# A change to a kernel

A Trainium2 kernel in Tile for eight cores. Each change is traced through the code before it is run; then its result is given, and at the end why.

## The inputs

From the reference program:

~~~python
kernel_name = 'mk_xattn_ffn_d1_seqx_r4_d8befa'
~~~

The reference program's inputs, by name, type and shape, before any split over the cores:

~~~text
x: bfloat16 [8, 256, 512]
ctx_2048: bfloat16 [8, 256, 512]
L0_xattn_time_decay: bfloat16 [512]
L0_xattn_time_first: bfloat16 [512]
L0_ffn_gate_w: bfloat16 [8, 512]
L0_ffn_w1: bfloat16 [8, 512, 2048]
L0_ffn_b1: bfloat16 [8, 2048]
L0_ffn_w2: bfloat16 [8, 2048, 512]
L0_ffn_b2: bfloat16 [8, 512]
~~~

## The kernel

This version passes the check below.

~~~python
import concourse.bass as bass
import concourse.tile as tile
from concourse import mybir
from concourse.masks import make_identity
from concourse.libnrt import get_dma_mask_from_physical, logical_to_physical_core_id, PhysicalAddress
F32 = mybir.dt.float32
BF16 = mybir.dt.bfloat16
F16 = mybir.dt.float16
U32 = mybir.dt.uint32
ACT = mybir.ActivationFunctionType
ALU = mybir.AluOpType
AX = mybir.AxisListType
EPS = 1e-5
UMAX = 75.0
SHIFT = 38.0
PRE = 4
W1_CHUNKS = [[(4, 4), (8, 4), (12, 4)]] * 2
TINY = 1e-12
N_ENG = 8
PIECES = [(0, 0, 256), (1, 256, 256), (0, 256, 256), (1, 0, 128), (1, 128, 128)]
AREAS = [(0, 0, 256, (0,)), (1, 256, 256, (1,)), (0, 256, 256, (2,)), (1, 0, 256, (3, 4))]
def input_shard_spec():
    m = ("core_a", "core_b", "hbm")
    return {"x": (m, None, None), "ctx_2048": (m, None, None)}
def _engines(mask, n):
    bits = [e for e in range(16) if mask >> e & 1][:n]
    assert len(bits) == n
    return sum(1 << e for e in bits)
class Pinned:
    def __init__(self, tc, eng):
        self.tc, self.eng = tc, eng
    def __getattr__(self, name):
        f = getattr(self.eng, name)
        return lambda *a, **k: self.tc.keep_in_program_order(f(*a, **k))
def kernel(tc, ins, outs):
    nc = tc.nc
    x, ctx = ins["x"], ins["ctx_2048"]
    td, tf = ins["L0_xattn_time_decay"], ins["L0_xattn_time_first"]
    gw, w1, b1 = ins["L0_ffn_gate_w"], ins["L0_ffn_w1"], ins["L0_ffn_b1"]
    w2, b2 = ins["L0_ffn_w2"], ins["L0_ffn_b2"]
    out = outs[0]
    with tc.sbuf_pool(name="sb", bufs=1) as sb, tc.sbuf_pool(name="wk", bufs=2) as wk:
        every = sb.tile([1, 8, 8], F32, name="every")
        gat = [sb.tile([128, 8, n], BF16, name=f"gat{i}") for i, (_, _, n, _) in enumerate(AREAS)]
        with tc.collective(
            replica_groups=[list(range(8))],
            shared_outs=[every[:], *[t[:] for t in gat]],
            sems=8,
        ) as cc:
            body(tc, nc, cc, sb, wk, every, gat, x, ctx, td, tf, gw, w1, b1, w2, b2, out)
def body(tc, nc, cc, sb, wk, every, gat, x, ctx, td, tf, gw, w1, b1, w2, b2, out):
    P = 128
    xt = sb.tile([P, 2, 512], BF16, name="xt")
    vt = sb.tile([P, 2, 512], BF16, name="vt")
    tdu = sb.tile([8, P], BF16, name="tdu")
    gwt = sb.tile([8, 512], BF16, name="gwt")
    b1t = sb.tile([P, P], BF16, name="b1t")
    pre = [sb.tile([P, 8, 4, 2 * P], BF16, name=f"pre{i}", tag=f"pre{i}") for i in range(2)]
    xv = x[0].rearrange("(p a) c -> p a c", p=P)
    nc.sync.dma_start(out=xt[:, 0], in_=xv[:, 0])
    nc.scalar.dma_start(out=xt[:, 1], in_=xv[:, 1])
    nc.scalar.preload_act_table_set("natural_log_exp_and_others")
    nc.sync.dma_start(out=tdu[0:4, :], in_=td.rearrange("(g p) -> g p", p=P))
    nc.scalar.dma_start(out=tdu[4:8, :], in_=tf.rearrange("(g p) -> g p", p=P))
    nc.sync.dma_start(out=vt[:], in_=ctx[0].rearrange("(p a) c -> p a c", p=P))
    nc.sync.dma_start(out=gwt[:], in_=gw[:, :])
    nc.sync.dma_start(out=b1t[:], in_=b1.rearrange("e (f p) -> (e f) p", p=P))
    def load_pre(i, e0, n):
        return nc.sync.dma_start(
            out=pre[i][:, e0 : e0 + n],
            in_=w1[e0 : e0 + n, :, i * 2 * P : (i + 1) * 2 * P].rearrange("e (kc p) f -> p e kc f", p=P),
        )
    for e in range(0, 8, 2):
        load_pre(0, e, 2)
    for e in range(0, 6, 2):
        load_pre(1, e, 2)
    V, S, G_, T = (Pinned(tc, e) for e in (nc.vector, nc.scalar, nc.gpsimd, nc.tensor))
    idb = sb.tile([P, P], BF16, name="idb")
    make_identity(nc, idb[:])
    b2r = sb.tile([P, 2, 512], BF16, name="b2r")
    G_.memset(b2r[:], 0.0)
    idh = sb.tile([P, P], F16, name="idh")
    V.tensor_copy(idh[:], idb[:])
    eps = sb.tile([P, 1], F32, name="eps")
    V.memset(eps[:], EPS)
    ones = sb.tile([P, P], BF16, name="ones")
    V.memset(ones[:], 1.0)
    h_tok = sb.tile([P, 2, 512], F32, name="h_tok")
    hnT = sb.tile([P, 4, 256], BF16, name="hnT")
    L = sb.tile([P, 2, 8], F32, name="L")
    b1T = sb.tile([P, P], F32, name="b1T")
    sel = sb.tile([1, 8], U32, name="sel")
    with tc.psum_pool(name="ps1", bufs=1) as ps1:
        AB = sb.tile([P, 4, 2, 130], BF16, name="AB")
        G_.memset(AB[:, :, 1, 0:1], TINY)
        st = sb.tile([P, 2, 6], F32, name="st")
        mv = sb.tile([P, 2, 2], F32, name="mv")
        rstd = sb.tile([P, 2], F32, name="rstd")
        xn = sb.tile([P, 2, 512], F16, name="xn")
        xT = ps1.tile([P, 4, 256], BF16, name="xT", tag="xT")
        vT = [ps1.tile([P, 2, 256], BF16, name=f"vT{i}", tag=t) for i, t in enumerate(("vT", "hK1"))]
        xS = sb.tile([P, 4, 256], BF16, name="xS")
        vS = sb.tile([P, 4, 256], BF16, name="vS")
        tdT = ps1.tile([P, 8], BF16, name="tdT", tag="hL")
        for a in range(2):
            for g in range(4):
                T.transpose(xT[:, g, a * P : (a + 1) * P], xt[:, a, g * P : (g + 1) * P], idb[:])
        T.transpose(tdT[:], tdu[:], idb[0:8, 0:8])
        def v_in(i):
            for g in range(2):
                for a in range(2):
                    c = (2 * i + g) * P
                    T.transpose(vT[i][:, g, a * P : (a + 1) * P], vt[:, a, c : c + P], idb[:])
        def norm(a, g):
            c = slice(g * 256, g * 256 + 256)
            V.tensor_scalar(
                xn[:, a, c], xt[:, a, c], mv[:, a, 0:1], rstd[:, a : a + 1], ALU.subtract, ALU.mult
            )
        kT = [ps1.tile([P, 256], F16, name=f"kT{g}", tag=f"kT{g}")[:] for g in range(2)]
        k23 = ps1.tile([P, 2, 256], F16, name="k23", tag="hK0")
        kT.extend((k23[:, 0], k23[:, 1]))
        def k_in(g, a):
            T.transpose(kT[g][:, a * P : (a + 1) * P], xn[:, a, g * P : (g + 1) * P], idh[:])
        par = sb.tile([P, 4], F32, name="par")
        eu = sb.tile([P, 4], F32, name="eu")
        ed = sb.tile([P, 4], F32, name="ed")
        dec = sb.tile([P, 4], F32, name="dec")
        dec2 = sb.tile([P, 4], F32, name="dec2")
        for a in range(2):
            V.bn_stats(st[:, a], xt[:, a])
            if a == 1:
                V.tensor_scalar(par[:], tdT[:, 4:8], -UMAX, UMAX, ALU.max, ALU.min)
                S.activation(dec[:], ed[:], ACT.Exp, scale=-1.0)
                S.activation(eu[:], par[:], ACT.Exp)
            V.bn_aggr(mv[:, a], st[:, a])
            S.activation(rstd[:, a : a + 1], mv[:, a, 1:2], ACT.Ln, bias=eps[:])
            S.activation(ed[:], tdT[:, 0:4], ACT.Exp) if a == 0 else S.activation(dec2[:], ed[:], ACT.Exp, scale=-2.0)
            S.activation(rstd[:, a : a + 1], rstd[:, a : a + 1], ACT.Exp, scale=-0.5)
        v_in(0)
        norm(0, 0)
        k_in(0, 0)
        k_in(1, 0)
        norm(0, 1)
        norm(1, 0)
        k_in(2, 0)
        k_in(3, 0)
        k_in(0, 1)
        k_in(1, 1)
        v_in(1)
        nmr = sb.tile([P, 1], F32, name="nmr")
        V.scalar_tensor_tensor(nmr[:], mv[:, 1, 0:1], -1.0, rstd[:, 1:2], ALU.mult, ALU.mult)
        V.tensor_copy(xS[:, 0:2], xT[:, 0:2])
        ru = sb.tile([P, 4], F32, name="ru")
        D = sb.tile([P, 4, P], BF16, name="D")
        DD = sb.tile([P, 4, P], BF16, name="DD")
        def diag(m, w, g, n):
            G_.affine_select(
                out=m[:, g : g + n], in_=w[:, g : g + n].unsqueeze(2).to_broadcast([P, n, P]),
                compare_op=ALU.is_equal, fill=0.0, base=0, pattern=[[0, n], [-1, P]], channel_multiplier=1,
            )
        diag(DD, dec, 0, 2)
        G_.tensor_scalar(ru[:], par[:], 0.0, None, ALU.max)
        diag(D, eu, 0, 2)
        diag(DD, dec, 2, 2)
        diag(D, eu, 2, 2)
        S.copy(vS[:, 0:2], vT[0][:])
        S.activation(
            xn[:, 1, 256:512], xt[:, 1, 256:512], ACT.Identity, bias=nmr[:], scale=rstd[:, 1:2]
        )
        yT = sb.tile([P, 4, 256], BF16, name="yT")
        gT = sb.tile([P, 4, 16], BF16, name="gT")
        st2 = sb.tile([P, 2, 2, 6], F32, name="st2")
        M = sb.tile([P, 4], F32, name="M")
        bia = sb.tile([P, 4], F32, name="bia")
        F1 = sb.tile([P, 4, 256], BF16, name="F1")
        t1 = sb.tile([P, 4, 256], BF16, name="t1")
        r = sb.tile([P, 4, 256], BF16, name="r")
        lden = sb.tile([P, 4, 256], F32, name="lden", tag="lden")
        def k_max(g):
            V.reduce_max(M[:, g : g + 1], kT[g], axis=AX.X, negate=True)
        def k_bias(g, n=1):
            V.scalar_tensor_tensor(
                bia[:, g : g + n], M[:, g : g + n], SHIFT, ru[:, g : g + n], ALU.add, ALU.subtract
            )
        def k_exp(g):
            S.activation(F1[:, g], kT[g], ACT.Exp, bias=bia[:, g : g + 1])
            G_.tensor_tensor(t1[:, g], F1[:, g], vS[:, g], ALU.mult)
        def pair(g, i, src):
            T.matmul(cP[g][:, i], DD[:, g], src[:, g, 0:P], start=True, stop=False)
            T.matmul(cP[g][:, i], idb[:], src[:, g, P : 2 * P], start=False, stop=True)
        def scan(g, i):
            V.tensor_tensor_scan(
                AB[:, g, i, 1 : P + 1], dec2[:, g : g + 1].to_broadcast([P, P]), cP[g][:, i], 0.0, ALU.mult, ALU.add
            )
        def ahead(dst, g, src):
            T.matmul(dst[:], D[:, g], src[:, g], start=True, stop=False)
            T.matmul(dst[:, P : 2 * P], idb[:], src[:, g, 0:P], start=False, stop=False)
        def rest(dst, g, i):
            T.matmul(dst[:, 0:P], idb[:], AB[:, g, i, 0:P], start=False, stop=False)
            T.matmul(dst[:, P : 2 * P], DD[:, g], AB[:, g, i, 0:P], start=False, stop=True)
        dn, nm = [None] * 4, [None] * 4
        def den0(g):
            dn[g] = ps1.tile([P, 256], F32, name=f"den{g}", tag=("hL", "hK1", "hK1", "hL")[g])
            ahead(dn[g], g, F1)
        def den1(g):
            rest(dn[g], g, 1)
            S.activation(lden[:, g], dn[g][:], ACT.Ln)
        def inv(g):
            S.activation(r[:, g], lden[:, g], ACT.Exp, scale=-1.0)
        def num0(g):
            nm[g] = ps1.tile([P, 256], F32, name=f"num{g}", tag=("m1", "vT")[g % 2])
            ahead(nm[g], g, t1)
        def num1(g):
            rest(nm[g], g, 0)
        def y(g):
            V.tensor_tensor(yT[:, g], nm[g][:], r[:, g], ALU.mult)
        def logit(src, g, first=False, last=False, halves=(0, 1)):
            for a in halves:
                T.matmul(
                    ST[:, a], src[:, g, a * P : (a + 1) * P], gT[:, g],
                    start=(first and a == 0), stop=(last and a == 1),
                )
        def h_add(g, halves=(0, 1)):
            for a in halves:
                T.matmul(
                    (hK, hX)[g // 2][a][:, g % 2 * P : (g % 2 + 1) * P],
                    yT[:, g, a * P : (a + 1) * P], idb[:], start=False, stop=(g % 2 == 1),
                )
        def x_part(i, a, tag):
            h = ps1.tile([P, 256], F32, name=f"h{i}{a}", tag=f"{tag}{a}")
            T.matmul(h[:], idb[:], xt[:, a, i * 256 : (i + 1) * 256], start=True, stop=False)
            return h
        def early(n, tag):
            e = ps1.tile([P, n], F32, name="early", tag=tag)
            T.matmul(e[:], idb[:], xt[:, 0, 0:n], start=True, stop=True)
        early(256, "hL")
        k_in(2, 1)
        k_in(3, 1)
        gP = ps1.tile([P, 4, 8], BF16, name="gP", tag="m1")
        for g in range(4):
            T.transpose(gP[:, g], gwt[:, g * P : (g + 1) * P], idb[0:8, 0:8])
        early(128, "hL")
        gTb = sb.tile([P, 4, 8], BF16, name="gTb")
        k_max(0)
        k_bias(0)
        k_max(1)
        k_bias(1)
        V.reduce_max(M[:, 2:4], k23[:], axis=AX.X, negate=True)
        k_bias(2, 2)
        cP = [ps1.tile([P, 2, P], F32, name=f"cP{g}", tag=f"kT{g}") for g in range(2)]
        k_exp(0)
        k_exp(1)
        S.copy(gTb[:], gP[:])
        S.copy(vS[:, 2:4], vT[1][:])
        k_exp(2)
        k_exp(3)
        gm = ps1.tile([P, 8], F32, name="gm", tag="m1")
        gmS = sb.tile([P, 1, 8], F32, name="gmS")
        g32 = sb.tile([P, 4, 8], F32, name="g32")
        pair(0, 1, F1)
        den0(0)
        pair(1, 1, F1)
        scan(0, 1)
        for g in range(4):
            T.matmul(gm[:], ones[:], gTb[:, g], start=(g == 0), stop=(g == 3))
        S.mul(gmS[:, 0], gm[:], 1.0 / 512)
        pair(0, 0, t1)
        scan(1, 1)
        den0(1)
        scan(0, 0)
        den1(0)
        pair(1, 0, t1)
        den1(1)
        G_.tensor_scalar(AB[:, :, 0, 0:1], vS[:, :, 0:1], TINY, None, ALU.mult)
        scan(1, 0)
        cP.extend(ps1.tile([P, 2, P], F32, name=f"cP{g}", tag=f"kT{g - 2}") for g in range(2, 4))
        pair(2, 1, F1)
        num0(0)
        num1(0)
        pair(3, 1, F1)
        scan(2, 1)
        inv(0)
        inv(1)
        num0(1)
        num1(1)
        scan(3, 1)
        den0(2)
        den1(2)
        pair(2, 0, t1)
        y(0)
        scan(2, 0)
        den0(3)
        den1(3)
        pair(3, 0, t1)
        inv(2)
        inv(3)
        y(1)
        scan(3, 0)
        G_.tensor_tensor(g32[:], gTb[:], gmS[:].to_broadcast([P, 4, 8]), ALU.subtract)
        G_.tensor_copy(gT[:, :, 0:8], g32[:])
        G_.tensor_tensor(gT[:, :, 8:16], g32[:], gT[:, :, 0:8], ALU.subtract)
        num0(2)
        num1(2)
        hK, hX = [x_part(0, 0, "hK"), x_part(0, 1, "hK")], []
        h_add(0)
        num0(3)
        num1(3)
        h_add(1)
        hX.extend(x_part(1, a, "kT") for a in range(2))
        S.copy(xS[:, 2:4], xT[:, 2:4])
        n3 = nm[3]
        V.bn_stats(st2[:, 0, 0], hK[0][:])
        y(2)
        ST = ps1.tile([P, 2, 16], F32, name="ST", tag="hL")
        for g in range(2):
            logit(xS, g, first=(g == 0))
            logit(yT, g)
        h_add(2)
        for a in range(2):
            c = slice(a * P, (a + 1) * P)
            V.tensor_tensor(yT[:, 3, c], n3[:, c], r[:, 3, c], ALU.mult)
            h_add(3, (a,))
        V.bn_stats(st2[:, 1, 0], hK[1][:])
        S.copy(h_tok[:, 0, 0:256], hK[0][:])
        for g in range(2, 4):
            logit(xS, g)
            logit(yT, g, last=(g == 3))
        for a in range(2):
            V.bn_stats(st2[:, a, 1], hX[a][:])
        warm = ps1.tile([P, 256], F32, name="warm", tag="xT")
        b1P = ps1.tile([P, P], BF16, name="b1P", tag="vT")
        T.transpose(b1P[:], b1t[:], idb[:])
        mv2 = sb.tile([P, 2, 2], F32, name="mv2")
        rs2 = sb.tile([P, 2], F32, name="rs2")
        stS = sb.tile([P, 2, 16], F32, name="stS")
        S.copy(stS[:], ST[:])
        S.copy(h_tok[:, 0, 256:512], hX[0][:])
        S.copy(b1T[:], b1P[:])
        Lr = sb.tile([P, 2, 8], F32, name="Lr")
        G_.tensor_tensor(Lr[:], stS[:, :, 0:8], stS[:, :, 8:16], ALU.add)
        for a in range(2):
            V.bn_aggr(mv2[:, a], st2[:, a])
        S.activation(rs2[:], mv2[:, :, 1], ACT.Ln, bias=eps[:])
        S.activation(rs2[:], rs2[:], ACT.Exp, scale=-0.5)
        ls = ps1.tile([1, 8], F32, name="ls", tag="m1")
        for a in range(2):
            T.matmul(ls[:], rs2[:, a : a + 1], Lr[:, a], start=(a == 0), stop=(a == 1))
        for a in range(2):
            G_.tensor_scalar(L[:, a], Lr[:, a], rs2[:, a : a + 1], None, ALU.mult)
        hn = sb.tile([P, 2, 512], BF16, name="hn")
        def hn_part(c):
            V.tensor_scalar(
                hn[:, 0, c * 256 : (c + 1) * 256], h_tok[:, 0, c * 256 : (c + 1) * 256], mv2[:, 0, 0:1], rs2[:, 0:1],
                ALU.subtract, ALU.mult,
            )
        nmr2 = sb.tile([P, 1], F32, name="nmr2")
        V.scalar_tensor_tensor(nmr2[:], mv2[:, 1, 0:1], -1.0, rs2[:, 1:2], ALU.mult, ALU.mult)
        mine = sb.tile([1, 8], F32, name="mine")
        sent = V.tensor_copy(mine[:], ls[:])
        tc.add_manual_dep(
            load_pre(1, 6, 2).ins, sent.ins.name,
            mybir.DependencyInfo(mybir.DependencyClass.Sync, mybir.DependencyReason.DATA),
            reason="the logits go first",
        )
        for c in range(2):
            hn_part(c)
            S.activation(
                hn[:, 1, c * 256 : (c + 1) * 256], (hK, hX)[c][1][:], ACT.Identity, bias=nmr2[:], scale=rs2[:, 1:2]
            )
        inc = cc.remote_dma_broadcast_einops(
            every[:], mine[:], remote_sem=cc.sems[0], repeat="R p f -> S p R f", local_sem=cc.sems[6]
        )
        cc.wait_inc(
            cc.sems[6], nc.gpsimd.remote_dma_broadcast_local_sem_inc,
            acquire_for_writing=[mine[:]], block_collective=True,
        )
        cc.wait_inc(cc.sems[0], inc, acquire=[every[:]])
        hnP = [ps1.tile([P, 2, 256], BF16, name=f"hnP{i}", tag=t) for i, t in enumerate(("vT", "m1"))]
        def touch(i, e, n=96):
            T.matmul(warm[:, 0:n], idb[:], pre[i][:, e, 0, 0:n], start=True, stop=True)
        for e in range(0, 8, 2):
            touch(0, e)
        for i in range(2):
            for a in range(2):
                for g in range(2):
                    c = (2 * i + g) * P
                    T.transpose(hnP[i][:, g, a * P : (a + 1) * P], hn[:, a, c : c + P], idb[:])
        for e in range(0, 6, 2):
            touch(1, e, 128)
        S.copy(hnT[:, 0:2], hnP[0][:])
        for c in range(2):
            S.copy(h_tok[:, 1, c * 256 : (c + 1) * 256], (hK, hX)[c][1][:])
        S.preload_act_table_set("gelu_apprx_tanh_and_others")
        tot = sb.tile([1, 8], F32, name="tot")
        V.reduce_sum(tot[:], every[:].rearrange("p s e -> p e s"), axis=AX.X)
        top = sb.tile([1, 8], F32, name="top")
        V.max(top[:], tot[:])
        V.max_index(sel[:], top[:], tot[:])
        V.tensor_copy(hnT[:, 2:4], hnP[1][:])
        w1s = [
            [sb.tile([P, 4, n * P], BF16, name=f"w1s{k}{c}") for c, (_, n) in enumerate(W1_CHUNKS[k])]
            for k in range(2)
        ]
        w2s = [sb.tile([P, 16, 512], BF16, name=f"w2s{k}") for k in range(2)]
        es, ep, ev = [], [], []
        def load_w1(k, c):
            f0, n = W1_CHUNKS[k][c]
            nc.sync.dma_start(
                out=w1s[k][c][:],
                in_=w1[bass.ds(es[k], 1), :, f0 * P : (f0 + n) * P].rearrange(
                    "o (kc p) f -> p (o kc) f", p=P
                ),
            )
        def load_w2(k, c):
            nc.sync.dma_start(
                out=w2s[k][:, c * 4 : (c + 1) * 4],
                in_=w2[bass.ds(es[k], 1), c * 512 : (c + 1) * 512, :].rearrange(
                    "o (f p) d -> p (o f) d", p=P
                ),
            )
        def experts(engine):
            _, v = nc.values_load_multi_w_load_instructions(
                sel[0:1, 0:2], engines=[engine], min_val=0, max_val=7,
                skip_runtime_bounds_check_because="max_index over 8 values is below 8",
            )
            return v
        es.extend(experts(mybir.EngineType.SP))
        for c in range(2):
            load_w1(0, c)
        for k in range(2):
            nc.sync.dma_start(out=b2r[0:P:32, k], in_=b2[bass.ds(es[k], 1), :].to_broadcast([4, 512]))
        load_w1(0, 2)
        for c in range(len(W1_CHUNKS[1])):
            load_w1(1, c)
        b2s = sb.tile([P, 2, 512], BF16, name="b2s")
        for c in range(4):
            load_w2(0, c)
        for c in range(4):
            load_w2(1, c)
        ev.extend(experts(mybir.EngineType.DVE))
        b1sel = sb.tile([P, 2, 16], F32, name="b1sel")
        for k in range(2):
            nc.vector.tensor_copy(b1sel[:, k], b1T[:, bass.ds(ev[k] * 16, 16)])
        dl = sb.tile([P, 2, 1], F32, name="dl")
        nc.vector.tensor_copy(dl[:], L[:, :, bass.ds(ev[0], 1)])
        nc.vector.tensor_tensor(dl[:], dl[:], L[:, :, bass.ds(ev[1], 1)], ALU.subtract)
        rw = sb.tile([P, 2, 2], F32, name="rw")
        G = [sb.tile([P, 16, 256], BF16, name=f"G{k}") for k in range(2)]
        SA = [sb.tile([P, 4, 4, 2, P], BF16, name=f"SA{k}") for k in range(2)]
        SB = [sb.tile([P, 4, 4, 2, 256], BF16, name=f"SB{k}", tag=f"pre{k}") for k in range(2)]
        acc = h_tok
        blocks = []
        tags = ("hK0", "hK1", "kT0", "kT1", "hL", "vT", "m1", "xT")
        def mm1(k, ft):
            n = len(blocks)
            ps = ps1.tile([P, 256], F32, name="hps", tag=tags[4 + n % 4 if n < 12 else (n - 12) % 8])
            blocks.append((k, ft))
            for kc in range(4):
                if ft < PRE:
                    w = pre[ft // 2][:, bass.ds(ep[k], 1), kc, ft % 2 * P : (ft % 2 + 1) * P].rearrange(
                        "p o f -> p (o f)"
                    )
                else:
                    c = max(i for i, (f0, _) in enumerate(W1_CHUNKS[k]) if f0 <= ft)
                    f = ft - W1_CHUNKS[k][c][0]
                    w = w1s[k][c][:, kc, f * P : (f + 1) * P]
                T.matmul(ps[:], w, hnT[:, kc], start=(kc == 0), stop=(kc == 3))
            nc.scalar.activation(
                G[k][:, ft], ps[:], ACT.Gelu_apprx_tanh, bias=b1sel[:, k, ft : ft + 1]
            )
        def A(k, a, i):
            return G[k].rearrange("p (c i j) t -> p c i j t", i=2, j=2)[:, :, i, :, a * P : (a + 1) * P]
        def B(k, i, c):
            return w2s[k].rearrange("p (c i j) d -> p c i j d", i=2, j=2)[:, :, i, :, c * 256 : (c + 1) * 256]
        def sa(k, i, eng, c=slice(0, 4)):
            x, y, op = (
                (A(k, 1, 0), A(k, 1, 1), ALU.add),
                (SA[k][:, 0], A(k, 0, 0), ALU.subtract),
                (A(k, 0, 0), A(k, 1, 0), ALU.subtract),
                (A(k, 0, 1), SA[k][:, 1], ALU.subtract),
            )[i - 1]
            eng.tensor_tensor(SA[k][:, i - 1, c], x[:, c], y[:, c], op)
        W = [w2s[k].rearrange("p (c i j) (h d) -> p c i h j d", i=2, j=2, h=2) for k in range(2)]
        def sums_b(k, c, steps=(0, 1, 2)):
            if 0 in steps:
                V.tensor_tensor(SB[k][:, 0:2, c], W[k][:, c, :, 1], W[k][:, c, 0], ALU.subtract)
            if 1 in steps:
                V.tensor_tensor(SB[k][:, 2, c], W[k][:, c, 1, 1], SB[k][:, 0, c], ALU.subtract)
            if 2 in steps:
                V.tensor_tensor(SB[k][:, 3, c], W[k][:, c, 1, 0], SB[k][:, 2, c], ALU.subtract)
        banks = {}
        free = list(tags[4:] + tags[:4])
        def pr(k, i):
            if (k, i) not in banks:
                free.append(free.pop(0))
                banks[k, i] = ps1.tile([P, 256], F32, name=f"pr{k}{i}", tag=free[-1])
            return banks[k, i]
        def prod(k, i, cs=range(4), cols=slice(0, 256), dst=None):
            dst = pr(k, i) if dst is None else dst
            l, r = {
                1: (A(k, 0, 0), B(k, 0, 0)),
                2: (A(k, 0, 1), B(k, 1, 0)),
                5: (SA[k][:, 0], SB[k][:, 0]),
                6: (SA[k][:, 1], SB[k][:, 2]),
                7: (SA[k][:, 2], SB[k][:, 1]),
                3: (SA[k][:, 3], B(k, 1, 1)),
                4: (A(k, 1, 1), SB[k][:, 3]),
            }[i]
            for c in cs:
                for f in range(2):
                    T.matmul(
                        dst[:], l[:, c, f], r[:, c, f, cols], start=(c == 0 and f == 0), stop=(c == 3 and f == 1)
                    )
        def part(a, c0, n=256):
            return acc[:, a, c0 : c0 + n]
        def add(k, src, a, c0, o=None):
            dst = part(a, c0, src.shape[-1])
            V.scalar_tensor_tensor(dst if o is None else o, src, rw[:, k, a : a + 1], dst, ALU.mult, ALU.add)
        def far(src, scale=None):
            t = wk.tile([P, 256], F32, name="far", tag="far", bufs=4)
            if scale is None:
                S.copy(t[:], src)
            else:
                S.activation(t[:], src, ACT.Copy, scale=scale)
            return t[:]
        def add_far(k, src, a, c0):
            G_.tensor_tensor(part(a, c0), part(a, c0), far(src, rw[:, k, a : a + 1]), ALU.add)
        p1 = [sb.tile([P, 256], F32, name=f"p1{k}") for k in range(2)]
        u2 = [sb.tile([P, 256], F32, name=f"u2{k}") for k in range(2)]
        u3 = [sb.tile([P, 256], F32, name=f"u3{k}") for k in range(2)]
        ov = out.rearrange("r (p a) c -> a p r c", a=2)
        o_area = [sb.tile([P, n], BF16, name=f"o{j}") for j, (_, _, n, _) in enumerate(AREAS)]
        def final(i, src):
            a, c0, n = PIECES[i]
            j = next(j for j, q in enumerate(AREAS) if i in q[3])
            a0, d0 = AREAS[j][1:3]
            o = o_area[j][:, c0 - a0 : c0 - a0 + n]
            add(1, src, a, c0, o)
            for arm in tc.SwitchCoreId([mybir.EngineType.Pool, mybir.EngineType.SP, mybir.EngineType.Activation]):
                rank = arm.logical % 8
                if rank == 0:
                    if i != AREAS[j][3][-1]:
                        continue
                    for q in AREAS[j][3]:
                        cc.wait_inc(cc.sems[1 + q], 7 * N_ENG, acquire=[gat[j][:]])
                    nc.scalar.dma_start(out=ov[a, :, 0, a0 : a0 + d0], in_=o_area[j][:])
                    nc.sync.dma_start(out=ov[a, :, 1:8, a0 : a0 + d0], in_=gat[j][:, 1:8])
                else:
                    me = int(arm) % 128
                    to = logical_to_physical_core_id(arm.logical - rank, arm.node_id_4, trn_type="TRN2")
                    pa = PhysicalAddress.from_phys(to, node_id=arm.node_id_4)
                    cc.remote_dma(
                        gat[j][:, rank, c0 - a0 : c0 - a0 + n],
                        o,
                        remote_sem=cc.sems[1 + i],
                        local_sem=cc.sems[7],
                        pid=pa.pnc,
                        routing_id=pa.rid,
                        dma_engine_mask=_engines(get_dma_mask_from_physical(me, to), N_ENG),
                    )
                    cc.wait_inc(cc.sems[7], N_ENG, acquire_for_writing=[o], block_collective=i == len(PIECES) - 1)
        ep.extend(experts(mybir.EngineType.PE))
        for i in range(2):
            for k in range(2):
                for ft in range(2 * i, 2 * i + 2):
                    mm1(k, ft)
        TH = sb.tile([P, 4, 2, P], BF16, name="TH")
        SW = sb.tile([P, 4, 2, 256], BF16, name="SW")
        cm = sb.tile([P, 4, 256], F32, name="cm", tag="lden")
        q1 = sb.tile([P, 256], F32, name="q1")
        v2, v3, v4 = (sb.tile([P, 256], F32, name=f"v{i}") for i in (2, 3, 4))
        hb = [[hnT[:, 2 * k : 2 * k + 2, j * P : (j + 1) * P] for j in range(2)] for k in range(2)]
        wa = [[w1s[0][0][:, 2 * k : 2 * k + 2, i * 256 : (i + 1) * 256] for k in range(2)] for i in range(2)]
        for i, x, y in ((0, hb[0][1], hb[0][0]), (2, hb[1][1], hb[0][1]), (1, hb[1][1], TH[:, 0]), (3, hb[1][0], TH[:, 1])):
            V.tensor_tensor(TH[:, i], x, y, ALU.subtract)
        for i, x, y, op in (
            (0, wa[1][0], wa[1][1], ALU.add),
            (1, SW[:, 0], wa[0][0], ALU.subtract),
            (2, wa[0][0], wa[1][0], ALU.subtract),
            (3, wa[0][1], SW[:, 1], ALU.subtract),
        ):
            V.tensor_tensor(SW[:, i], x, y, op)
        px = {}
        def xprod(i):
            l, r = {
                1: (wa[0][0], hb[0][0]),
                2: (wa[0][1], hb[1][0]),
                5: (SW[:, 0], TH[:, 0]),
                6: (SW[:, 1], TH[:, 1]),
                7: (SW[:, 2], TH[:, 2]),
                3: (SW[:, 3], hb[1][1]),
                4: (wa[1][1], TH[:, 3]),
            }[i]
            p = ps1.tile([P, 256], F32, name=f"px{i}", tag=tags[len(px) % 4])
            px[i] = p[:]
            for f in range(2):
                for kc in range(2):
                    c = slice(f * P, (f + 1) * P)
                    T.matmul(p[:, c], l[:, kc, c], r[:, kc], start=(kc == 0), stop=(kc == 1))
        def xsum(i, j, x, y):
            fb = "p (f t) -> p f t"
            V.tensor_tensor(
                cm[:, 2 * i : 2 * i + 2, j * P : (j + 1) * P], x.rearrange(fb, f=2), y[:].rearrange(fb, f=2), ALU.add
            )
        nc.scalar.activation(rw[:, 0, :], dl[:, :, 0], ACT.Tanh, scale=0.5)
        nc.scalar.activation(rw[:, 1, :], dl[:, :, 0], ACT.Tanh, scale=-0.5)
        V.tensor_scalar(rw[:], rw[:], 0.5, 0.5, ALU.mult, ALU.add)
        def late_gelu(f):
            nc.scalar.activation(G[0][:, 4 + f], cm[:, f], ACT.Gelu_apprx_tanh, bias=b1sel[:, 0, 4 + f : 5 + f])
        xprod(1)
        S.copy(q1[:], px[1])
        xprod(2)
        xsum(0, 0, px[2], q1)
        xprod(6)
        V.tensor_tensor(v2[:], px[6], q1[:], ALU.add)
        xprod(7)
        V.tensor_tensor(v3[:], px[7], v2[:], ALU.add)
        V.stream_shuffle(
            b2s.rearrange("p k c -> p (k c)").bitcast(U32), b2r.rearrange("p k c -> p (k c)").bitcast(U32), [0] * 32
        )
        mm1(0, 8)
        xprod(5)
        V.tensor_tensor(v4[:], px[5], v2[:], ALU.add)
        xsum(1, 1, px[5], v3)
        xprod(3)
        xsum(0, 1, px[3], v4)
        mm1(0, 9)
        xprod(4)
        xsum(1, 0, px[4], v3)
        for ft in range(10, 16):
            mm1(0, ft)
            if ft < 14:
                late_gelu(ft - 10)
        db2 = sb.tile([P, 512], BF16, name="db2")
        V.tensor_tensor(db2[:], b2s[:, 0], b2s[:, 1], ALU.subtract)
        for i in (1, 3, 2, 4):
            sa(0, i, G_, 0)
        G_.tensor_tensor(acc[:], acc[:], b2s[:, 1:2].to_broadcast([P, 2, 512]), ALU.add)
        for i in (1, 3, 2, 4):
            sa(0, i, G_, 2)
        for a in range(2):
            V.scalar_tensor_tensor(acc[:, a], db2[:], rw[:, 0, a : a + 1], acc[:, a], ALU.mult, ALU.add)
        for c in (1, 3):
            for i in (1, 3, 2, 4):
                sa(0, i, V, c)
        for i in (1, 3, 2, 4):
            sa(1, i, G_, 0)
        for ft in range(PRE, 16):
            mm1(1, ft)
            if ft % 4 == 3:
                for i in (1, 3, 2, 4):
                    sa(1, i, V if ft < 8 else G_, ft // 4)
                if ft == 7:
                    sums_b(0, 0, (0, 1))
        for c in range(1, 4):
            sums_b(0, c, (0,))
            sums_b(0, c - 1, (2,))
            sums_b(0, c, (1,))
        prod(0, 1, range(3))
        prod(0, 2, range(3))
        prod(0, 1, (3,))
        prod(0, 2, (3,))
        S.copy(p1[0][:], pr(0, 1)[:])
        add_far(0, pr(0, 1)[:], 0, 0)
        add_far(0, pr(0, 2)[:], 0, 0)
        sums_b(1, 0, (0,))
        sums_b(0, 3, (2,))
        sums_b(1, 0, (1,))
        prod(0, 5)
        add_far(0, pr(0, 5)[:], 0, 256)
        add_far(0, pr(0, 5)[:], 1, 256)
        prod(0, 6)
        V.tensor_tensor(u2[0][:], pr(0, 6)[:], p1[0][:], ALU.add)
        prod(0, 7)
        add_far(0, u2[0][:], 0, 256)
        sums_b(1, 1, (0,))
        sums_b(1, 0, (2,))
        sums_b(1, 1, (1,))
        V.tensor_tensor(u3[0][:], pr(0, 7)[:], u2[0][:], ALU.add)
        prod(0, 3)
        add_far(0, pr(0, 3)[:], 0, 256)
        prod(1, 1, range(3))
        prod(1, 2, range(3))
        sums_b(1, 2, (0,))
        sums_b(1, 1, (2,))
        sums_b(1, 2, (1,))
        prod(1, 1, (3,))
        prod(1, 2, (3,))
        S.copy(p1[1][:], pr(1, 1)[:])
        add_far(0, u3[0][:], 1, 256)
        add_far(0, u3[0][:], 1, 0)
        sums_b(1, 3, (0,))
        sums_b(1, 2, (2,))
        sums_b(1, 3, (1,))
        add(1, pr(1, 1)[:], 0, 0)
        final(0, pr(1, 2)[:])
        prod(1, 5)
        add(1, pr(1, 5)[:], 1, 256)
        add_far(1, pr(1, 5)[:], 0, 256)
        prod(1, 6)
        V.tensor_tensor(u2[1][:], pr(1, 6)[:], p1[1][:], ALU.add)
        add_far(1, u2[1][:], 1, 0)
        prod(1, 7)
        add(1, u2[1][:], 1, 256)
        final(1, pr(1, 7)[:])
        sums_b(1, 3, (2,))
        add(1, u2[1][:], 0, 256)
        prod(1, 3)
        final(2, pr(1, 3)[:])
        add(1, pr(1, 7)[:], 1, 0)
        prod(0, 4)
        add(0, pr(0, 4)[:], 1, 0)
        for i in range(2):
            free.append(free.pop(0))
            last = ps1.tile([P, P], F32, name=f"last{i}", tag=free[-1])
            prod(1, 4, cols=slice(i * P, (i + 1) * P), dst=last)
            final(3 + i, last[:])
~~~

## The check

Each version is built for the chip and then run in the instruction-level simulator with its race detector on. The run must end, and the outputs must be finite and agree with the reference within bounds. A version can fail by a data race, a semaphore race, a deadlock, NaN or inf, wrong values, a read of memory that it has not written, or a refusal by the build. The simulator fills memory that was never written with NaN and refuses most reads of bytes that still belong to an earlier tile. Tile gives a tile its slot at its first write; tiles of one tag take their slots in the order in which the code first writes them, while other ready work may be reordered; a deadlock over slots is found when the kernel is built. The race detector takes semaphore waits and drains, with what follows from them, as order. Queue order serves between TensorE's matmuls and transposes, except in the row-tile case below; on another engine it does not order a compute instruction's write after an earlier compute instruction's read, whatever the distance. It also counts as data races, when nothing orders them, two engines on one PSUM bank and 32-partition quadrant, reads included; two matmuls from different row tiles of one tiling mode into one bank and quadrant; and two Pool instructions in which different Q7 cores both read or both write the same 16 partitions, the cores being counted from each operand's start partition. A wait on an engine's compute instruction covers its earlier compute instructions. Most reads of SBUF or PSUM bytes last written under another tensor's name are refused, padding included.

## Change 1, to the kernel above

~~~diff
--- before.py
+++ after.py
@@ -185,12 +185,15 @@
         def k_exp(g):
             S.activation(F1[:, g], kT[g], ACT.Exp, bias=bia[:, g : g + 1])
             G_.tensor_tensor(t1[:, g], F1[:, g], vS[:, g], ALU.mult)
+        cP = {}
+        cT = {(0, 1): "kT0", (1, 1): "kT1", (0, 0): "vT", (1, 0): "kT0", (2, 1): "kT1", (3, 1): "hK0", (2, 0): "kT0", (3, 0): "kT1"}
         def pair(g, i, src):
-            T.matmul(cP[g][:, i], DD[:, g], src[:, g, 0:P], start=True, stop=False)
-            T.matmul(cP[g][:, i], idb[:], src[:, g, P : 2 * P], start=False, stop=True)
+            cP[g, i] = ps1.tile([P, P], F32, name=f"cP{g}{i}", tag=cT[g, i])
+            T.matmul(cP[g, i][:], DD[:, g], src[:, g, 0:P], start=True, stop=False)
+            T.matmul(cP[g, i][:], idb[:], src[:, g, P : 2 * P], start=False, stop=True)
         def scan(g, i):
             V.tensor_tensor_scan(
-                AB[:, g, i, 1 : P + 1], dec2[:, g : g + 1].to_broadcast([P, P]), cP[g][:, i], 0.0, ALU.mult, ALU.add
+                AB[:, g, i, 1 : P + 1], dec2[:, g : g + 1].to_broadcast([P, P]), cP[g, i][:], 0.0, ALU.mult, ALU.add
             )
         def ahead(dst, g, src):
             T.matmul(dst[:], D[:, g], src[:, g], start=True, stop=False)
@@ -246,49 +249,47 @@
         k_max(1)
         k_bias(1)
         V.reduce_max(M[:, 2:4], k23[:], axis=AX.X, negate=True)
-        k_bias(2, 2)
-        cP = [ps1.tile([P, 2, P], F32, name=f"cP{g}", tag=f"kT{g}") for g in range(2)]
         k_exp(0)
         k_exp(1)
         S.copy(gTb[:], gP[:])
+        pair(0, 1, F1)
+        scan(0, 1)
+        k_bias(2, 2)
         S.copy(vS[:, 2:4], vT[1][:])
+        G_.tensor_scalar(AB[:, :, 0, 0:1], vS[:, :, 0:1], TINY, None, ALU.mult)
         k_exp(2)
         k_exp(3)
         gm = ps1.tile([P, 8], F32, name="gm", tag="m1")
         gmS = sb.tile([P, 1, 8], F32, name="gmS")
         g32 = sb.tile([P, 4, 8], F32, name="g32")
-        pair(0, 1, F1)
         den0(0)
         pair(1, 1, F1)
-        scan(0, 1)
+        scan(1, 1)
+        pair(0, 0, t1)
+        scan(0, 0)
         for g in range(4):
             T.matmul(gm[:], ones[:], gTb[:, g], start=(g == 0), stop=(g == 3))
         S.mul(gmS[:, 0], gm[:], 1.0 / 512)
-        pair(0, 0, t1)
-        scan(1, 1)
+        den1(0)
         den0(1)
-        scan(0, 0)
-        den1(0)
         pair(1, 0, t1)
         den1(1)
-        G_.tensor_scalar(AB[:, :, 0, 0:1], vS[:, :, 0:1], TINY, None, ALU.mult)
         scan(1, 0)
-        cP.extend(ps1.tile([P, 2, P], F32, name=f"cP{g}", tag=f"kT{g - 2}") for g in range(2, 4))
+        num0(0)
         pair(2, 1, F1)
-        num0(0)
         num1(0)
-        pair(3, 1, F1)
         scan(2, 1)
         inv(0)
         inv(1)
+        pair(3, 1, F1)
+        scan(3, 1)
         num0(1)
         num1(1)
-        scan(3, 1)
-        den0(2)
-        den1(2)
         pair(2, 0, t1)
         y(0)
         scan(2, 0)
+        den0(2)
+        den1(2)
         den0(3)
         den1(3)
         pair(3, 0, t1)
@@ -309,8 +310,8 @@
         hX.extend(x_part(1, a, "kT") for a in range(2))
         S.copy(xS[:, 2:4], xT[:, 2:4])
         n3 = nm[3]
+        y(2)
         V.bn_stats(st2[:, 0, 0], hK[0][:])
-        y(2)
         ST = ps1.tile([P, 2, 16], F32, name="ST", tag="hL")
         for g in range(2):
             logit(xS, g, first=(g == 0))
~~~

### Trace

1. The diff, hunk by hunk.
 - `cP` becomes a dict. `cT` gives each of eight `pair` products its own `[P, P]` F32 tile (512 B per partition) under tags kT0, kT1, vT or hK0. `pair` creates the tile; `scan` reads `cP[g, i][:]`.
 - `k_bias(2, 2)` moves after `scan(0, 1)`; `pair(0, 1, F1)` moves up; the Pool write of `AB[:, :, 0, 0:1]` moves before `k_exp(2)`; scans, pairs, `den` and `num` calls are reordered; both lists of `cP` tiles go.
 - `y(2)` moves ahead of `V.bn_stats(st2[:, 0, 0], hK[0][:])`.

2. Names and keys. `pair` is called with (0,1), (1,1), (0,0), (1,0), (2,1), (3,1), (2,0), (3,0): eight calls, and all eight keys are in `cT`. Every `scan(g, i)` comes after its `pair(g, i)`. The old `cP[g][:, i]` and the new `cP[g, i][:]` are both [128, 128] F32 in PSUM, so the scan operand stays legal. No remaining line uses `cP.extend`.

3. Tag kT0, order of first writes: kT[0], cP01, cP10, cP20, hX[0]. Does each predecessor's last reader come earlier on its queue? kT[0] is read by `k_max(0)` and `k_exp(0)`, both before `pair(0, 1)`. cP01 is read by `scan(0, 1)`, before `pair(1, 0)`. cP10 is read by `scan(1, 0)`, before `pair(2, 0)`. cP20 is read by `scan(2, 0)`, before `x_part(1, 0, "kT")`. No cycle here.

4. Tag kT1: kT[1], cP11, cP21, cP30, hX[1]. The last readers are `k_exp(1)`, `scan(1, 1)`, `scan(2, 1)` and `scan(3, 0)`; each is written before the successor's first matmul.

5. Tag vT now carries vT[0], cP00, num1, num3, b1P. vT[0] is read by `S.copy(vS[:, 0:2], vT[0][:])`, well before `pair(0, 0, t1)`. cP00 is read by `scan(0, 0)`, before `num0(1)`. num1 is read by `y(1)`, before `num0(3)`. num3 is read through `n3` before b1P. Each slot is freed in turn.

6. Tag hK0: k23, cP31, h00. k23 is read by the `reduce_max`, `k_exp(2)` and `k_exp(3)`, all before `pair(3, 1, F1)`; `scan(3, 1)` precedes `x_part(0, 0, "hK")`. Tag hK1: vT[1], den1, den2, h01. vT[1]'s copy to `vS[:, 2:4]` precedes `den0(1)`; the Ln of den1 precedes `den0(2)`; the Ln of den2 precedes h01. Tag hL: den0's Ln precedes `den0(3)`. Tag m1: gP, gm, num0, num2, with `S.mul` before `num0(0)` and `y(0)` before `num0(2)`.

7. Can the early `scan(0, 1)` hold VectorE in a circle? It waits for `pair(0, 1)`, which waits for `k_exp(0)`, which needs `k_bias(0)`, earlier on VectorE. TensorE's earlier entries, among them the `gP` transposes and `early(128, "hL")`, need no later vector work. `k_bias(2, 2)` follows, and ScalarE's `k_exp(2)` waits for it behind two copies that depend only on earlier results. The circle does not exist.

8. Does the moved Pool write read finished data? `vS[:, :, 0:1]` covers all four groups; `S.copy(vS[:, 2:4], vT[1][:])` stands just above it. It writes column 0 of i = 0, first read by `num1(0)`, later. `scan(g, 0)` fills columns 1 to 128, and `rest` reads 0:128. Column 0 of i = 1 comes from the old memset. Written before read in every case; the Pool operands all start at partition 0.

9. Values. The first matmul of each pair has `start=True` and now owns its bank. The Trainium skill's PSUM page says such a start clears the written bits of the whole 2 KiB bank over its quadrants; no other open group lives there, since num1 and cP00 do not overlap in time. Den groups: `ahead`, then `rest`; each `scan(g, 1)` precedes `den1(g)`, and each `scan(g, 0)` precedes `num1(g)`. The arithmetic is unchanged.

10. `y(2)` before `bn_stats`: `y(2)` needs `num1(2)` and `inv(2)`, both already written. `bn_stats` needs `h_add(0)` and `h_add(1)`, which need `y(0)` and `y(1)`. `h_add(2)` comes after `y(2)` and writes hX, not hK. Nothing waits backwards.

11. Forecast: a pass. The riskiest new access is cP00 in tag vT between vT[0] and num1; `scan(0, 0)` ahead of `num0(1)` closes it, and Tile places the waits. No fault was found in values, slots or order.

Verdict before the run: it passes the check (chance of passing: 91 in 100).

### Result

The version passed the check.

## Why change 1 passed

A near version read memory that it had not written, or went out of bounds:

~~~text
concourse.bass_interp.WorkerFailure: Worker process crashed during simulation: 1 (exit code 1), 2 (exit code 1), 3 (exit code 1), 4 (exit code 1), 5 (exit code 1), 7 (exit code 1), 8 (exit code 1)
Worker 1 raised RuntimeError: Attempt to read data for sbuf tensor bia_227 (id: 48) accessed memory that's uninitialized
(The other workers' errors are in this exception's `raised`, and on stderr.)
~~~

From that version to this one:

~~~diff
--- before.py
+++ after.py
@@ -253,4 +253,7 @@
         k_exp(1)
         S.copy(gTb[:], gP[:])
+        pair(0, 1, F1)
+        scan(0, 1)
+        k_bias(2, 2)
         S.copy(vS[:, 2:4], vT[1][:])
         G_.tensor_scalar(AB[:, :, 0, 0:1], vS[:, :, 0:1], TINY, None, ALU.mult)
@@ -260,7 +263,4 @@
         gmS = sb.tile([P, 1, 8], F32, name="gmS")
         g32 = sb.tile([P, 4, 8], F32, name="g32")
-        pair(0, 1, F1)
-        scan(0, 1)
-        k_bias(2, 2)
         den0(0)
         pair(1, 1, F1)
~~~

The easiest place to break was the move of `k_bias(2, 2)`. `k_exp(g)` runs `S.activation(F1[:, g], kT[g], ACT.Exp, bias=bia[:, g : g + 1])`, so `k_exp(2)` and `k_exp(3)` read columns 2 and 3 of `bia`, and only `k_bias(2, 2)` writes those. In this version it is written after `scan(0, 1)` and above `k_exp(2)`, so the read has a producer to wait for. Its input is ready too: `V.reduce_max(M[:, 2:4], k23[:], axis=AX.X, negate=True)` stands earlier.

The near version had the same three lines, `pair(0, 1, F1)`, `scan(0, 1)` and `k_bias(2, 2)`, just above `den0(0)`, after both exponentials. Its message is a read of uninitialized memory in `bia_227`. The columns are not printed, but columns 0 and 1 are written by `k_bias(0)` and `k_bias(1)` before their readers, so columns 2 and 3 follow from the code. Tile tracks dependencies in the order the code writes accesses: a later write cannot feed an earlier read. The message shows the effect of that rule.

Putting the scan ahead of the bias makes no circle, because `pair(0, 1, F1)` needs `k_exp(0)`, whose bias comes from `k_bias(0)`. The per-product tiles also hold: `scan(0, 0)` reads the `vT` tile before `num0(1)` takes that tag.

On a chip. No chip run of this version is shown, and a pass in the simulator leaves that open.

The trace in hindsight. Step 7 decided it: it puts `k_bias(2, 2)` after the early scan, has "ScalarE's `k_exp(2)` waits for it", and rules out a circle. It never asks outright who writes `bia` columns 2 and 3 before they are read. Step 11 then names the `vT` tag as the riskiest access, while the near version failed on `bia`. Steps 3 to 6 recount correctly: each tag's last reader is written before the next tile's first matmul. The result settles the slot order at the build, and the moved `AB` write in the simulator only.

To carry over. When a producer of several columns is moved among its consumers, check column by column that its write still stands above the first read, as Tile takes dependencies from the written order. Then check that whatever was placed ahead of it does not wait on those same consumers.
